# A change to a kernel

A Trainium2 kernel in raw Bass. Each change is traced through the code before it is run; then its result is given, and at the end why.

## The inputs

From the reference program:

~~~python
kernel_name = 'mk_flamingo_gated_d1_seqx_r8_87c24e'
~~~

The reference program's inputs, by name, type and shape:

~~~text
x: float32 [4, 512, 128]
ctx_2048: float32 [4, 77, 256]
mask_BxS2_if0: int32 [4, 77]
g_xattn: float32 [1]
g_ffn: float32 [1]
L0_xattn_W_in: float32 [128, 128]
L0_xattn_b_in: float32 [128]
L0_xattn_g_res: float32 [128]
L0_xattn_g_init: float32 [256]
L0_ffn_norm_gamma: float32 [128]
L0_ffn_slot_norm_gamma: float32 [128]
L0_ffn_slot_embeds: float32 [8, 64, 128]
L0_ffn_w1: float32 [8, 128, 512]
L0_ffn_b1: float32 [8, 512]
L0_ffn_w2: float32 [8, 512, 128]
L0_ffn_b2: float32 [8, 128]
~~~

## The kernel

This version passes the check below. Parts that the changes do not touch are left out, as marked.

~~~python
from contextlib import ExitStack
import numpy as np
import concourse.bass as bass
from concourse import mybir
F32 = mybir.dt.float32
BF16 = mybir.dt.bfloat16
F32R = mybir.dt.float32r
I32 = mybir.dt.int32
ALU = mybir.AluOpType
ACT = mybir.ActivationFunctionType
AX = mybir.AxisListType
P = 128
B, N, D = 4, 512, 128
NT = N // P
PL, DG = 77, 256
E, S = 8, 64
ES = E * S
ET = ES // P
HID = 4 * D
HT = HID // P
BS = B * S
LN_EPS = 1e-5
RMS_EPS = 1e-5
DEPOOL_EPS = 0.001
NORM_FLOOR = 1e-12
VROWS = E * HT + E + 3
V_B2, V_GRES, V_NG, V_SG = E * HT, E * HT + E, E * HT + E + 1, E * HT + E + 2
C_ID = 0
C_DEC = C_ID + P
C_TRI = C_DEC + PL + 1
C_Q = C_TRI + PL
C_BLK = C_Q + 1
C_SEL = C_BLK + B * B
C_ROWS = C_SEL + B
C_GINIT = C_ROWS + D
C_GATES = C_GINIT + D
C_ALL = C_GATES + 2
# ... lines 38 to 52 left out
def flamingo_kernel(nc, x, ctx_in, lens, W_in, b_in, slot_embeds, w1, w2, small, out):
    with ExitStack() as stack:
        def sb(name, shape, dt=F32):
            return stack.enter_context(nc.sbuf_tensor(name, shape, dt))
        def ps(name, shape=(P, 512)):
            return stack.enter_context(nc.psum_tensor(name, list(shape), F32))
        def sem(name):
            return stack.enter_context(nc.semaphore(name))
        cst = sb("cst", [P, C_ALL])
        ident = cst[:, C_ID:C_ID + P]
        x_sb = sb("x_sb", [P, B, N])
        x1 = sb("x1", [P, B, N])
        y_sb = x_sb
        cols = sb("cols", [P, VROWS])
        iota = sb("iota", [PL, N])
        tanh_g = sb("tanh_g", [P, 2])
        gn_gs = sb("gn_gs", [P, 1])
        W_sb = sb("W_sb", [P, D])
        WT = sb("WT", [P, D])
        slot_raw = sb("slot_raw", [P, ET, D])
        slot_sq = sb("slot_sq", [P, D])
        slot_ss = sb("slot_ss", [P, ET])
        slot_n = sb("slot_n", [P, ET, D])
        snT = sb("snT", [P, ES])
        snT_hi = sb("snT_hi", [P, ES], F32R)
        snT_lo = sb("snT_lo", [P, ES], F32R)
        ctx_sb = sb("ctx_sb", [PL, B, DG])
        ctx_sq = sb("ctx_sq", [PL, DG])
        ctx_ss = sb("ctx_ss", [PL, B])
        patch = sb("patch", [PL + 1, B, D])
        depool = sb("depool", [PL + 1, B, D])
        lens_i = sb("lens_i", [PL, B], I32)
        lens_f = sb("lens_f", [PL, B])
        bound_w = sb("bound_w", [PL, B])
        bound = sb("bound", [PL, B])
        hits = sb("hits", [PL, B, N], BF16)
        blk_bf = sb("blk_bf", [PL, B, B], BF16)
        ones_bf = sb("ones_bf", [B, PL + 1], BF16)
        bound_row = sb("bound_row", [B, N])
        cap = sb("cap", [B, N])
        count = sb("count", [B, N])
        plug_blk = sb("plug_blk", [B, B, N], BF16)
        onehot = sb("onehot", [PL + 1, N])
        half_neg = sb("half_neg", [P, NT * B])
        stats1 = sb("stats1", [P, B * NT, 6])
        mv1 = sb("mv1", [P, B * NT, 2])
        var1 = sb("var1", [P, B * NT])
        c1 = sb("c1", [P, B * NT])
        stats2 = sb("stats2", [P, NT, 6])
        mv2 = sb("mv2", [P, NT, 2])
        floor2 = sb("floor2", [P, NT])
# ... lines 104 to 110 left out
        zs = sb("zs", [P, B, NT, D + 1])
        zT_hi = sb("zT_hi", [P, NT, P], F32R)
        zT_lo = sb("zT_lo", [P, NT, P], F32R)
        logits0 = sb("logits0", [P, ES])
        cmax = sb("cmax", [P, ES])
        nmD = sb("nmD", [P, ET])
        nm_rows = sb("nm_rows", [P, ES])
        nmC = sb("nmC", [P, NT])
        sumC = sb("sumC", [P, NT])
        rD = sb("rD", [P, ET])
        rC = sb("rC", [P, B, NT])
        scC = sb("scC", [P, B, NT])
        Dn = sb("Dn", [P, NT, ES])
        C = sb("C", [P, NT, ES])
        CT = sb("CT", [P, B, ET, N])
        slots_sb = sb("slots_sb", [P, ET, D])
        slotsT = sb("slotsT", [P, E, B, S])
        w1_sb = sb("w1_sb", [P, E, HID])
        w2_sb = sb("w2_sb", [P, E, HT, D])
        h = sb("h", [P, 2, HT, BS])
        eoT = sb("eoT", [P, B, ES])
        eo = sb("eo", [P, ET, B, D])
        pL = [ps(f"pL{i}") for i in range(4)]
        pT = [ps(f"pT{i}") for i in range(2)]
        pM = ps("pM")
        pR = ps("pR")
        ld = {k: sem("ld_" + k) for k in ("small", "W", "slots", "ctx", "bin", "lens")}
        ld_x = [sem(f"ld_x{b}") for b in range(B)]
        ld_w = [sem(f"ld_w{e}") for e in range(E)]
        st_y = sem("st_y")
        s_half = sem("s_half")
        s_cap = sem("s_cap")
        s_bf = sem("s_bf")
        s_lensf = sem("s_lensf")
        s_cum = sem("s_cum")
        s_bound = sem("s_bound")
        s_hits = sem("s_hits")
        s_cnt = sem("s_cnt")
        s_plug = sem("s_plug")
        s_count = sem("s_count")
        s_colsp = sem("s_colsp")
        s_cols = sem("s_cols")
# ... lines 153 to 178 left out
        t_out = sem("t_out")
# ... lines 180 to 203 left out
        slotsT_ready = sem("slotsT_ready")
# ... lines 205 to 218 left out
        PER_TURN = NT + 2
        FIRST = 3 + NT
        HALF = NT // 2
        def t_hT(c):
            return FIRST + PER_TURN * (c - 2), 1
        def t_zT(c):
            return FIRST + PER_TURN * (c - 2) + 4, 1
        def t_C(b, i, ahead):
            if i == NT - 1:
                if ahead > 1:
                    return FIRST + PER_TURN * b + 1, 0
                u = FIRST + PER_TURN * (B - 2) + (0 if ahead else NT)
            else:
                if ahead:
                    return FIRST + PER_TURN * (b - 1) + (2, 3, 5)[i], (1, 0, 0)[i]
                u = FIRST + PER_TURN * (b - 1) + 1 + i
            return u, u % 2
        T2 = t_C(B - 1, NT - 1, 0)[0] + 1
        @block.sync
        def _(sp):
            sp.dma_start(x_sb[:, 0, :], x[0].rearrange("(p t) d -> p (t d)", t=NT)).then_inc(ld_x[0], 16)
            sp.dma_start(cst[:], small).then_inc(ld["small"], 16)
            sp.dma_start(W_sb[:], W_in).then_inc(ld["W"], 16)
            sp.dma_start(slot_raw[:], slot_embeds.rearrange("e s d -> (e s) d").rearrange("(j p) d -> p j d", p=P)).then_inc(ld["slots"], 16)
            for b in range(1, B):
                sp.dma_start(x_sb[:, b, :], x[b].rearrange("(p t) d -> p (t d)", t=NT)).then_inc(ld_x[b], 16)
            for e in range(E):
                sp.dma_start(w1_sb[:, e, :], w1[e]).then_inc(ld_w[e], 16)
                sp.dma_start(w2_sb[:, e, :, :], w2[e].rearrange("(j p) d -> p j d", p=P)).then_inc(ld_w[e], 16)
            for b in range(B):
                sp.wait_ge(y_ready, b + 1)
                sp.dma_start(out[b].rearrange("(p t) d -> p (t d)", t=NT), y_sb[:, b, :]).then_inc(st_y, 16)
            sp.wait_ge(st_y, 16 * B)
        @block.gpsimd
        def _(pool):
            nc.gpsimd.memset(half_neg[:], -0.5).then_inc(s_half, 1)
            nc.gpsimd.iota(iota[:], [[1, N]], base=0, channel_multiplier=0,
                           allow_small_or_imprecise_dtypes=True).then_inc(s_iota, 1)
            nc.gpsimd.memset(ms[:], 1.0).then_inc(s_ms, 1)
            nc.gpsimd.memset(ones_bf[:, 0:PL], 1.0).then_inc(s_bf, 1)
            nc.gpsimd.memset(ones_bf[:, PL:], 0.0).then_inc(s_bf, 1)
            pool.wait_ge(ld["lens"], 16)
            nc.gpsimd.tensor_copy(lens_f[:], lens_i[:]).then_inc(s_lensf, 1)
            pool.wait_ge(ld["small"], 16)
            nc.gpsimd.tensor_copy(blk_bf[:], cst[0:PL, C_BLK:C_BLK + B * B].rearrange("p (b c) -> p b c", b=B)).then_inc(s_bf, 1)
            nc.gpsimd.memset(zs[:, :, :, D:], 1.0).then_inc(s_ones, 1)
            def pow_half(dst, src, parts, n):
                return nc.gpsimd.tensor_tensor(dst, src, half_neg[0:parts, 0:n], ALU.pow)
            pool.wait_ge(s_half, 1)
            pool.wait_ge(s_var1, 1)
            pow_half(c1[:, 0:NT], var1[:, 0:NT], P, NT).then_inc(s_c1, 1)
            pool.wait_ge(s_ms0, 1)
            pow_half(rms[0:PL, 0:1], ms[0:PL, 0:1], PL, 1).then_inc(s_rms, 1)
            nc.gpsimd.memset(cap[:], float(PL - 1)).then_inc(s_cap, 1)
            pool.wait_ge(s_msr, 1)
            pow_half(rms[:, 1:], ms[:, 1:], P, B + ET - 1).then_inc(s_rms, 1)
            pool.wait_ge(s_var1, 2)
            pow_half(c1[:, NT:2 * NT], var1[:, NT:2 * NT], P, NT).then_inc(s_c1, 1)
            def second_scale(c):
                pool.wait_ge(var2_ready, c + 1)
                pow_half(c2[:], var2[:], P, NT).then_inc(c2_ready, 1)
            def norm1(c):
                tiles = bass.ds(c * NT, NT)
                mean = mv1[:, tiles, 0:1].broadcast_to([P, NT, D])
                nc.gpsimd.tensor_tensor(z1[:], x_sb[:, c, :].rearrange("p (t d) -> p t d", d=D), mean, ALU.subtract).then_inc(s_centred, 1)
                pool.wait_ge(s_centred, c)
                nc.gpsimd.tensor_tensor(z1[:], z1[:], c1[:, tiles].rearrange("p (t a) -> p t a", a=1).broadcast_to([P, NT, D]), ALU.mult).then_inc(z1_ready, 1)
            def keep_z(c):
                pool.wait_ge(z_ready, c + 1)
                if not isinstance(c, int) or c:
                    pool.wait_ge(zp_ready, c)
                nc.gpsimd.tensor_tensor(zs[:, c, :, 0:D], z[:], zs[:, 0, :, D:].broadcast_to([P, NT, D]), ALU.mult).then_inc(zs_ready, 1)
            def norm2(c):
                pool.wait_ge(zlo_ready, c)
                pool.wait_ge(zs_ready, c)
                pool.wait_ge(mv2_ready, c + 1)
                nc.gpsimd.tensor_tensor(z[:, HALF:, :], x1[:, c, HALF * D:].rearrange("p (t d) -> p t d", d=D),
                                        mv2[:, HALF:, 0:1].broadcast_to([P, NT - HALF, D]), ALU.subtract).then_inc(s_centred2, 1)
                second_scale(c)
                pool.wait_ge(c2_ready, c + 1)
                pool.wait_ge(s_centred2, c)
                nc.gpsimd.tensor_tensor(z[:, HALF:, :], z[:, HALF:, :], c2[:, HALF:].rearrange("p (t a) -> p t a", a=1).broadcast_to([P, NT - HALF, D]),
                                        ALU.mult).then_inc(zp_ready, 1)
            def shift0(b):
                pool.wait_ge(nm_rows_ready, b + 1)
                nc.gpsimd.tensor_tensor(Dn[:, 0, :], logits0[:], nm_rows[:], ALU.add).then_inc(shifted0, 1)
            pool.wait_ge(s_c1, 2)
            norm1(1)
            second_scale(0)
            keep_z(0)
            norm2(1)
            keep_z(1)
            pool.wait_ge(s_var1, 3)
            pow_half(c1[:, 2 * NT:], var1[:, 2 * NT:], P, NT * (B - 2)).then_inc(s_c1, 1)
            pool.wait_ge(s_c1, 3)
            norm1(2)
            def turn(b, more):
                shift0(b)
                norm2(b + 2)
                keep_z(b + 2)
                if more:
                    norm1(b + 3)
            with pool.Fori(0, B - 3) as b:
                turn(b, True)
            turn(B - 3, False)
            shift0(B - 2)
            shift0(B - 1)
        @block.scalar
        def _(act):
            act.dma_start(lens_i[:], lens).then_inc(ld["lens"], 16)
            act.dma_start(ctx_sb[:], ctx_in.rearrange("b p d -> p b d")).then_inc(ld["ctx"], 16)
            act.dma_start(patch[PL:PL + 1, :, :], b_in.rearrange("(a c d) -> a c d", a=1, c=1).broadcast_to([1, B, D])).then_inc(ld["bin"], 16)
            act.wait_ge(ld["ctx"], 16)
            for b in range(B):
                if b:
                    act.wait_ge(s_ctxss, b)
                nc.scalar.activation(ctx_sq[:], ctx_sb[:, b, :], ACT.Square, accum_out=ctx_ss[:, b:b + 1]).then_inc(s_ctxss, 1)
            act.wait_ge(ld["slots"], 16)
            for j in range(ET):
                if j:
                    act.wait_ge(s_slotss, j)
                nc.scalar.activation(slot_sq[:], slot_raw[:, j, :], ACT.Square, accum_out=slot_ss[:, j:j + 1]).then_inc(s_slotss, 1)
            act.wait_ge(ld["small"], 16)
            nc.scalar.activation(tanh_g[:], cst[:, C_GATES:C_GATES + 2], ACT.Tanh).then_inc(s_tanh, 1)
            def copy_out(u, dst, bank):
                act.wait_ge(t_done, u + 1)
                nc.scalar.activation(dst, pT[bank][:].rearrange("p (t q) -> p t q", q=P), ACT.Copy).then_inc(t_out, 1)
            def out_hT(c, use):
                act.wait_ge(a2_done, c)
                copy_out(use[0], hT[:], use[1])
            def out_zT(use):
                copy_out(use[0], zT_hi[:], use[1])
            def exp_C(b, i):
                act.wait_ge(max_done, 4 * b + i + 1)
                nc.scalar.activation(C[:, i, :], pL[i][:], ACT.Exp, bias=nmC[:, i:i + 1], accum_out=sumC[:, i:i + 1]).then_inc(expC_done, 1)
            def exp_D(b, i):
                if i == 0:
                    act.wait_ge(shifted0, b + 1)
                else:
                    act.wait_ge(shifted, (NT - 1) * b + i)
                nc.scalar.activation(Dn[:, i, :], Dn[:, i, :], ACT.Exp).then_inc(expD_done, 1)
            def out_C(b, i, after):
                u, bank = t_C(b, i, after)
                copy_out(u, CT[:, b, :, i * P:(i + 1) * P], bank)
            def keep_logits0(b):
                act.wait_ge(max_done, 4 * b + 1)
                nc.scalar.activation(logits0[:], pL[0][:], ACT.Copy).then_inc(cmax_begun, 1)
            def out_rows(b):
                act.wait_ge(nmT_done, b + 1)
                nc.scalar.activation(nm_rows[:], pR[:], ACT.Copy).then_inc(nm_rows_ready, 1)
            def out_slotsT(b):
                act.wait_ge(slotsT_done, b + 1)
                nc.scalar.activation(slotsT[:, :, b, :], pM[:].rearrange("p (e s) -> p e s", e=E), ACT.Copy,
                                     scale=cols[:, V_NG:V_NG + 1]).then_inc(slotsT_ready, 1)
            def tokens_softmax(c, after):
                exp_C(c, 2)
                out_C(c, 1, after)
                if after:
                    out_zT(t_zT(c + 1))
                exp_C(c, 3)
                out_C(c, 2, after)
            def turn(b, after):
                out_rows(b)
                if after > 1:
                    out_hT(b + 2, t_hT(b + 2))
                out_C(b, NT - 1, after)
                exp_D(b, 0)
                if after:
                    keep_logits0(b + 1)
                    exp_C(b + 1, 0)
                exp_D(b, 1)
                exp_D(b, 2)
                exp_D(b, 3)
                if after:
                    exp_C(b + 1, 1)
                    out_C(b + 1, 0, after - 1)
                    tokens_softmax(b + 1, after - 1)
                out_slotsT(b)
            copy_out(0, hT[:], 0)
            act.wait_ge(s_depp, 1)
            nc.scalar.activation(depool[:, 0, :], pL[3][0:PL + 1, 0:D], ACT.Copy).then_inc(s_dep0, 1)
            act.wait_ge(s_count, 1)
            for b in range(B):
                nc.scalar.activation(plug_blk[:, b, :], count[:], ACT.Relu, scale=cst[0:B, C_SEL + b:C_SEL + b + 1]).then_inc(s_plug, 1)
            out_hT(1, (1, 1))
            act.wait_ge(s_depp, 2)
            nc.scalar.activation(depool[:, 1:, :], pL[3][0:PL + 1, D:].rearrange("p (b d) -> p b d", d=D), ACT.Copy).then_inc(s_dep, 1)
            act.wait_ge(s_gg, 1)
            act.wait_ge(s_snTp, 1)
            nc.scalar.activation(snT[:], pL[2][:], ACT.Copy, scale=gn_gs[:, 0:1]).then_inc(s_snT, 1)
            act.wait_ge(s_snT, 1)
            nc.scalar.activation(snT_hi[:], snT[:], ACT.Copy).then_inc(s_snT, 1)
            out_zT((2, 0))
            keep_logits0(0)
            exp_C(0, 0)
            exp_C(0, 1)
            out_C(0, 0, 2)
            act.wait_ge(s_cols, 1)
            tokens_softmax(0, 2)
            with act.Fori(0, B - 2) as b:
# ... lines 419 to 421 left out
            for e in range(E):
                if e >= 2:
                    act.wait_ge(eoT_done, e - 1)
                for j in range(HT):
                    k = e * HT + j
                    act.wait_ge(h_done, k // 2 + 1)
                    nc.scalar.activation(h[:, e % 2, j, :], pL[(k // 2) % 4][:, (k % 2) * BS:(k % 2 + 1) * BS],
                                         ACT.Gelu, bias=cols[:, k:k + 1]).then_inc(gelu_done, 1)
        @block.vector
        def _(dve):
            steps = [0]
            def step(ins):
                steps[0] += 1
                ins.then_inc(s_dve, 1)
                dve.wait_ge(s_dve, steps[0])
            def mean_var1(b):
                dve.wait_ge(ld_x[b], 16)
                for t in range(NT):
                    last = nc.vector.bn_stats(stats1[:, b * NT + t, :], x_sb[:, b, t * D:(t + 1) * D])
                step(last)
                for t in range(NT):
                    last = nc.vector.bn_aggr(mv1[:, b * NT + t, :], stats1[:, b * NT + t, :])
                step(last)
            def shift_var1(b0, b1_):
                return nc.vector.tensor_scalar(var1[:, b0 * NT:b1_ * NT], mv1[:, b0 * NT:b1_ * NT, 1], 1e-10 / (1 + 1e-5), None, ALU.add)
            def make_onehot(c):
                dve.wait_ge(bc_done, c + 1)
                nc.vector.tensor_scalar(onehot[:], pR[0:PL + 1, :], cst[0:PL + 1, C_Q:C_Q + 1], None, ALU.is_equal).then_inc(onehot_ready, 1)
            def residual1(c):
                dve.wait_ge(a2_done, c + 1)
                nc.vector.scalar_tensor_tensor(x1[:, c, :], pM[:], tanh_g[:, 0:1], x_sb[:, c, :], ALU.mult, ALU.add).then_inc(x1_ready, 1)
            def stats_of_x1(c):
                for t in range(NT):
                    last = nc.vector.bn_stats(stats2[:, t, :], x1[:, c, t * D:(t + 1) * D])
                return last.then_inc(stats2_ready, 1)
            def aggregate():
                for t in range(NT):
                    last = nc.vector.bn_aggr(mv2[:, t, :], stats2[:, t, :])
                last.then_inc(mv2_ready, 1)
            def clamp_var2(c, link):
                dve.wait_ge(mv2_ready, c + 1)
                k = NORM_FLOOR ** 2 / D
                link(nc.vector.tensor_scalar(floor2[:], mv2[:, :, 1], LN_EPS, k, ALU.add, ALU.mult))
                nc.vector.tensor_tensor(var2[:], mv2[:, :, 1], floor2[:], ALU.max).then_inc(var2_ready, 1)
            def zT_rest(use):
                dve.wait_ge(t_out, use[0] + 1)
                nc.vector.tensor_tensor(zT_lo[:].rearrange("d t q -> d (t q)"), pT[use[1]][:],
                                        zT_hi[:].bitcast(F32).rearrange("d t q -> d (t q)"), ALU.subtract).then_inc(zlo_ready, 1)
            def norm2(c, tiles):
                dve.wait_ge(c2_ready, c + 1)
                if not isinstance(c, int) or c:
                    dve.wait_ge(zs_ready, c)
                for t in range(tiles):
                    last = nc.vector.tensor_scalar(z[:, t, :], x1[:, c, t * D:(t + 1) * D], mv2[:, t, 0:1], c2[:, t:t + 1],
                                                   ALU.subtract, ALU.mult)
                return last
            def norm1(c):
                for t in range(NT):
                    last = nc.vector.tensor_scalar(z1[:, t, :], x_sb[:, c, t * D:(t + 1) * D], mv1[:, c * NT + t, 0:1],
                                                   c1[:, bass.ds(c * NT + t, 1)], ALU.subtract, ALU.mult)
                last.then_inc(z1_ready, 1)
            def scale_patches(b0, b1_):
                for b in range(b0, b1_):
                    last = nc.vector.scalar_tensor_tensor(patch[0:PL, b, :], ctx_sb[:, b, 0:D], rms[0:PL, b:b + 1],
                                                          cst[0:PL, C_GINIT:C_GINIT + D], ALU.mult, ALU.mult)
                last.then_inc(s_patch, 1)
            mean_var1(0)
            shift_var1(0, 1).then_inc(s_var1, 1)
            dve.wait_ge(s_cum, 1)
            step(nc.vector.tensor_scalar(bound_w[:], pR[0:PL, 0:B], 1.0, float(N), ALU.is_lt, ALU.mult))
            step(nc.vector.scalar_tensor_tensor(bound[:], pR[0:PL, 0:B], -1.0, bound_w[:], ALU.add, ALU.add))
            dve.wait_ge(s_iota, 1)
            for b in range(B):
                nc.vector.tensor_scalar(hits[:, b, :], iota[:], bound[:, b:b + 1], None, ALU.is_equal).then_inc(s_hits, 1)
            dve.wait_ge(s_ms, 1)
            dve.wait_ge(s_ctxss, 1)
            nc.vector.tensor_scalar(ms[0:PL, 0:1], ctx_ss[:, 0:1], 1.0 / DG, RMS_EPS, ALU.mult, ALU.add).then_inc(s_ms0, 1)
            dve.wait_ge(s_c1, 1)
            norm1(0)
            dve.wait_ge(s_colsp, 1)
            nc.vector.tensor_copy(cols[:], pL[0][:, 0:VROWS]).then_inc(s_cols, 1)
            dve.wait_ge(s_rms, 1)
            scale_patches(0, 1)
            dve.wait_ge(s_cnt, 1)
            step(nc.vector.tensor_scalar(bound_row[:], pR[0:B, :], 1.0, None, ALU.min))
            dve.wait_ge(s_cap, 1)
            nc.vector.tensor_tensor_scan(count[:], bound_row[:], cap[:], -1.0, ALU.add, ALU.min).then_inc(s_count, 1)
            dve.wait_ge(s_cols, 1)
            dve.wait_ge(s_WTp, 1)
            nc.vector.tensor_scalar(WT[:], pL[1][:, 0:D], cols[:, V_GRES:V_GRES + 1], float((1 + 1e-5) ** -0.5), ALU.mult, ALU.mult).then_inc(s_WT, 1)
            dve.wait_ge(s_ctxss, B)
            dve.wait_ge(s_slotss, ET)
            nc.vector.tensor_scalar(ms[0:PL, 1:B], ctx_ss[:, 1:B], 1.0 / DG, RMS_EPS, ALU.mult, ALU.add)
            nc.vector.tensor_scalar(ms[:, B:], slot_ss[:], NORM_FLOOR ** 2, 1.0 / D, ALU.max, ALU.mult).then_inc(s_msr, 1)
            make_onehot(0)
            mean_var1(1)
# ... lines 518 to 520 left out
            for j in range(ET):
                last = nc.vector.tensor_scalar(slot_n[:, j, :], slot_raw[:, j, :], rms[:, B + j:B + j + 1], None, ALU.mult)
            last.then_inc(s_slotn, 1)
            nc.vector.tensor_tensor(gn_gs[:], cols[:, V_NG:V_NG + 1], cols[:, V_SG:V_SG + 1], ALU.mult).then_inc(s_gg, 1)
            dve.wait_ge(s_tanh, 1)
            residual1(0)
# ... lines 527 to 534 left out
            dve.wait_ge(s_snT, 2)
            nc.vector.tensor_tensor(snT_lo[:], snT[:], snT_hi[:].bitcast(F32), ALU.subtract).then_inc(snlo_ready, 1)
            zT_rest((2, 0))
            residual1(1)
# ... lines 539 to 543 left out
            def token_max(b, i):
                dve.wait_ge(logits_done, 4 * b + i + 1)
                return nc.vector.tensor_reduce(nmC[:, i:i + 1], pL[i][:], AX.X, ALU.max, negate=True)
            def slot_max(b, i):
                if i == 1:
                    dve.wait_ge(cmax_begun, b + 1)
                else:
                    dve.wait_ge(max_done, 4 * b + i)
                return nc.vector.tensor_tensor(cmax[:], logits0[:] if i == 1 else cmax[:], pL[i][:], ALU.max).then_inc(max_done, 1)
            def reduce_slot_max(b):
                dve.wait_ge(cmaxT_done, b + 1)
                nc.vector.tensor_reduce(nmD[:], pR[:].rearrange("p (j n) -> p j n", n=P), AX.X, ALU.max, negate=True).then_inc(nm_ready, 1)
            def shift(b, i):
                dve.wait_ge(nm_rows_ready, b + 1)
                nc.vector.tensor_tensor(Dn[:, i, :], pL[i][:], nm_rows[:], ALU.add).then_inc(shifted, 1)
            token_max(0, 0).then_inc(max_done, 1)
            token_max(0, 1)
# ... lines 561 to 571 left out
            LINKS = (1, 1, 2)
            def turn(b, before, after):
                links = [0]
                def link(ins):
                    links[0] += 1
                    ins.then_inc(s_dve, 1)
                    dve.wait_ge(s_dve, before + links[0])
                dve.wait_ge(expC_done, 4 * b + NT)
                nc.vector.reciprocal(rC[:, b, :], sumC[:]).then_inc(rC_ready, 1)
                shift(b, 1)
                if after > 1:
                    make_onehot(b + 2)
                shift(b, 2)
                shift(b, 3)
                if after:
                    token_max(b + 1, 0).then_inc(max_done, 1)
                if after > 1:
                    residual1(b + 2)
                    dve.wait_ge(x1_ready, b + 3)
                if after:
                    token_max(b + 1, 1)
                if after > 1:
                    stats_of_x1(b + 2)
                    dve.wait_ge(stats2_ready, b + 3)
                if after:
                    slot_max(b + 1, 1)
                if after > 1:
                    aggregate()
                    clamp_var2(b + 2, link)
                if after:
                    token_max(b + 1, 2)
                    slot_max(b + 1, 2)
                dve.wait_ge(slots_done, b + 1)
                nc.vector.reciprocal(rD[:, 0:ET - 1], pM[:, 0:(ET - 1) * (D + 1)].rearrange("p (j d) -> p j d", d=D + 1)[:, :, D])
                link(nc.vector.reciprocal(rD[:, ET - 1:], pR[:, D:D + 1]))
                nc.vector.tensor_tensor(slots_sb[:, 0:ET - 1, :], pM[:, 0:(ET - 1) * (D + 1)].rearrange("p (j d) -> p j d", d=D + 1)[:, :, 0:D],
                                        rD[:, 0:ET - 1].rearrange("p (j a) -> p j a", a=1).broadcast_to([P, ET - 1, D]), ALU.mult)
                nc.vector.tensor_scalar(slots_sb[:, ET - 1, :], pR[:, 0:D], rD[:, ET - 1:], None, ALU.mult).then_inc(slots_out, 1)
                if after > 1:
                    norm2(b + 2, HALF).then_inc(z_ready, 1)
                if after:
                    token_max(b + 1, 3)
                    slot_max(b + 1, 3)
                if after > 1:
                    zT_rest(t_zT(b + 2))
                if after:
                    reduce_slot_max(b + 1)
                assert links[0] == LINKS[after], links
            with dve.Fori(0, B - 2) as b:
                turn(b, base + LINKS[2] * b, 2)
            turn(B - 2, base + LINKS[2] * (B - 2), 1)
            turn(B - 1, base + LINKS[2] * (B - 2) + LINKS[1], 0)
            dve.wait_ge(rC_ready, B)
            nc.vector.tensor_scalar(scC[:], rC[:], tanh_g[:, 1:2], None, ALU.mult).then_inc(sc_ready, 1)
            dve.wait_ge(sc_ready, 1)
            def out_eo(i):
                dve.wait_ge(eo_done, i + 1)
                nc.vector.tensor_copy(eo[:, i, :, :], pT[i % 2][:].rearrange("p (b d) -> p b d", b=B)).then_inc(eo_ready, 1)
            for e in range(E):
                if e >= 3 and e % 2:
# ... lines 632 to 634 left out
                nc.vector.tensor_scalar(eoT[:, :, e * S:(e + 1) * S], bank[:, 0:BS].rearrange("p (b s) -> p b s", b=B),
                                        cols[:, V_B2 + e:V_B2 + e + 1], None, ALU.add).then_inc(eoT_ready, 1)
            out_eo(ET - 1)
            for b in range(B):
# ... lines 639 to 644 left out
        def _(pe):
            mm = nc.tensor.matmul
            pe.wait_ge(ld["small"], 16)
            pe.wait_ge(s_lensf, 1)
            mm(pR[0:PL, 0:B], cst[0:PL, C_TRI:C_TRI + PL], lens_f[:], start=True, stop=True).then_inc(s_cum, 1)
            nc.tensor.transpose(pL[0][:, 0:VROWS], cst[0:VROWS, C_ROWS:C_ROWS + D], cst[0:VROWS, C_ID:C_ID + VROWS]).then_inc(s_colsp, 1)
            pe.wait_ge(ld["W"], 16)
            nc.tensor.transpose(pL[1][:, 0:D], W_sb[:], ident).then_inc(s_WTp, 1)
            def transposes(u, bank, srcs, free):
                if free:
                    pe.wait_ge(t_out, u - 1)
                for k, src in enumerate(srcs):
                    last = nc.tensor.transpose(pT[bank][:, k * P:(k + 1) * P], src, ident)
                last.then_inc(t_done, 1)
            def tr_hT(c, use, free=True):
                pe.wait_ge(z1_ready, c + 1)
                transposes(*use, [z1[:, t, :] for t in range(NT)], free)
            def tr_zT(c, use, free=True):
                pe.wait_ge(z_ready, c + 1)
                if not isinstance(c, int) or c:
                    pe.wait_ge(zp_ready, c)
                transposes(*use, [z[:, t, :] for t in range(NT)], free)
            def spread_plug(c):
                mm(pR[0:PL + 1, :], ones_bf[:], plug_blk[:, c, :].rearrange("b (p t) -> b t p", t=NT), start=True, stop=True).then_inc(bc_done, 1)
            def residual_W(c):
                pe.wait_ge(t_out, (t_hT(c) if not isinstance(c, int) or c > 1 else (c, c))[0] + 1)
                for t in range(NT):
                    mm(pM[:, t * D:(t + 1) * D], hT[:, t, :], WT[:], start=(t == 0), stop=False)
            def residual_depool(c):
                pe.wait_ge(onehot_ready, c + 1)
                for t in range(NT):
                    last = mm(pM[:, t * D:(t + 1) * D], onehot[:, t * P:(t + 1) * P], depool[:, c, :], start=False, stop=(t == NT - 1))
                last.then_inc(a2_done, 1)
            def logits(b, i):
                if i and not (isinstance(b, int) and b == 0):
                    pe.wait_ge(shifted, (NT - 1) * (b - 1) + i)
                for n, (a, c) in enumerate(((zT_hi, snT_hi), (zT_lo, snT_hi), (zT_hi, snT_lo))):
                    last = mm(pL[i][:], a[:, i, :], c[:], start=(n == 0), stop=(n == 2))
                last.then_inc(logits_done, 1)
            pe.wait_ge(s_bf, 3)
            for b in range(B):
                pe.wait_ge(s_hits, b + 1)
                last = mm(pR[0:B, :], blk_bf[:, b, :], hits[:, b, :], start=(b == 0), stop=(b == B - 1))
            last.then_inc(s_cnt, 1)
            tr_hT(0, (0, 0), False)
            pe.wait_ge(ld["bin"], 16)
            pe.wait_ge(s_patch, 1)
            mm(pL[3][0:PL + 1, 0:D], cst[0:PL + 1, C_DEC:C_DEC + PL + 1], patch[:, 0, :], start=True, stop=True).then_inc(s_depp, 1)
            pe.wait_ge(s_plug, 1)
            spread_plug(0)
            pe.wait_ge(s_dep0, 1)
# ... lines 696 to 698 left out
            pe.wait_ge(s_patch, 2)
            mm(pL[3][0:PL + 1, D:], cst[0:PL + 1, C_DEC:C_DEC + PL + 1], patch[:, 1:, :].rearrange("p b d -> p (b d)"), start=True, stop=True).then_inc(s_depp, 1)
            pe.wait_ge(s_slotn, 1)
            for j in range(ET):
                last = nc.tensor.transpose(pL[2][:, j * P:(j + 1) * P], slot_n[:, j, :], ident)
            last.then_inc(s_snTp, 1)
            tr_hT(1, (1, 1), False)
            pe.wait_ge(s_plug, B)
            spread_plug(1)
            pe.wait_ge(s_dep, 1)
# ... lines 709 to 713 left out
            def tr_C(b, i, after):
                pe.wait_ge(expC_done, 4 * b + i + 1)
                transposes(*t_C(b, i, after), [C[:, i, j * P:(j + 1) * P] for j in range(ET)], True)
            def tr_cmax(b):
                pe.wait_ge(max_done, 4 * b + NT)
                for j in range(ET):
                    last = nc.tensor.transpose(pR[:, j * P:(j + 1) * P], cmax[:, j * P:(j + 1) * P], ident)
                last.then_inc(cmaxT_done, 1)
            def tr_nm(b):
                pe.wait_ge(nm_ready, b + 1)
                for j in range(ET):
                    last = nc.tensor.transpose(pR[:, j * P:(j + 1) * P], nmD[:, j:j + 1].broadcast_to([P, P]), ident)
                last.then_inc(nmT_done, 1)
            def maxima_and_C(c, after, between):
                tr_C(c, 1, after)
                if after:
                    tr_zT(c + 1, t_zT(c + 1))
                between()
                tr_cmax(c)
                tr_C(c, 2, after)
                if after:
                    pe.wait_ge(zlo_ready, c + 2)
                    logits(c + 1, 0)
                tr_nm(c)
# ... lines 738 to 743 left out
            def turn(b, after):
                def slots(t):
                    pe.wait_ge(expD_done, 4 * b + t + 1)
                    for j in range(ET):
                        dst = pM[:, j * (D + 1):(j + 1) * (D + 1)] if j < ET - 1 else pR[:, 0:D + 1]
                        last = mm(dst, Dn[:, t, j * P:(j + 1) * P], zs[:, b, t, :],
                                  start=(t == 0 and j in (0, ET - 1)), stop=(t == NT - 1 and j >= ET - 2))
                    return last
                def tr_slots():
                    pe.wait_ge(slots_out, b + 1)
                    for j in range(ET):
                        last = nc.tensor.transpose(pM[:, j * P:(j + 1) * P], slots_sb[:, j, :], ident)
                    last.then_inc(slotsT_done, 1)
                if after > 1:
                    tr_hT(b + 2, t_hT(b + 2))
                tr_C(b, NT - 1, after)
                if after > 1:
                    pe.wait_ge(nm_rows_ready, b + 1)
                    spread_plug(b + 2)
                    residual_W(b + 2)
                if after:
                    logits(b + 1, 1)
                if after > 1:
                    residual_depool(b + 2)
                if after:
                    logits(b + 1, 2)
                    logits(b + 1, 3)
                pe.wait_ge(zs_ready, b + 1)
                if after > 1:
                    pe.wait_ge(x1_ready, b + 3)
                else:
                    pe.wait_ge(slotsT_ready, b)
                slots(0)
                slots(1)
                slots(2)
                slots(3).then_inc(slots_done, 1)
                if after:
                    tr_C(b + 1, 0, after - 1)
                    maxima_and_C(b + 1, after - 1, tr_slots)
                else:
                    tr_slots()
            with pe.Fori(0, B - 2) as b:
                turn(b, 2)
            turn(B - 2, 1)
            turn(B - 1, 0)
            def hidden(e):
                pe.wait_ge(ld_w[e], 32)
                for j in range(HT):
                    k = e * HT + j
                    if k % 2 == 0 and k >= 8:
                        pe.wait_ge(gelu_done, k - 6)
                    last = mm(pL[(k // 2) % 4][:, (k % 2) * BS:(k % 2 + 1) * BS], w1_sb[:, e, j * P:(j + 1) * P],
                              slotsT[:, e, :, :].rearrange("d b s -> d (b s)"), start=True, stop=True)
                    if k % 2:
                        last.then_inc(h_done, 1)
            def down(e):
                pe.wait_ge(gelu_done, HT * (e + 1))
                bank = pM if e % 2 == 0 else pR
                if e >= 2:
                    pe.wait_ge(eoT_ready, e - 1)
                for j in range(HT):
                    last = mm(bank[:, 0:BS], w2_sb[:, e, j, :], h[:, e % 2, j, :], start=(j == 0), stop=(j == HT - 1))
                last.then_inc(eoT_done, 1)
            def tr_eo(i):
                pe.wait_ge(eoT_ready, 2 * i + 2)
                if i >= 2:
                    pe.wait_ge(eo_ready, i - 1)
                for b in range(B):
                    last = nc.tensor.transpose(pT[i % 2][:, b * P:(b + 1) * P], eoT[:, b, i * P:(i + 1) * P], ident)
                last.then_inc(eo_done, 1)
            pe.wait_ge(slotsT_ready, B)
            hidden(0)
            pe.wait_ge(t_out, T2)
            for e in range(E):
                if e + 1 < E:
                    hidden(e + 1)
                if e >= 2 and e % 2 == 0:
                    tr_eo(e // 2 - 1)
                down(e)
            tr_eo(ET - 1)
            pe.wait_ge(eo_ready, ET)
            pe.wait_ge(gelu_done, E * HT)
            for b in range(B):
                for t in range(NT):
# ... lines 828 to 830 left out
_INS = ['x', 'ctx_2048', 'mask_BxS2_if0', 'L0_xattn_W_in', 'L0_xattn_b_in', 'L0_ffn_slot_embeds', 'L0_ffn_w1',
        'L0_ffn_w2', 'small']
def kernel(**inputs):
# ... lines 834 to 849 left out
    for name in _INS:
        a = _np.ascontiguousarray(given[name])
        arrays[f"in_{name}"] = a
        args.append(nc.dram_tensor(f"in_{name}", a.shape, _mybir.dt.from_np(a.dtype), kind="ExternalInput").ap())
    y = nc.dram_tensor("out_y", (B, N, D), F32, kind="ExternalOutput").ap()
# ... lines 855 to 858 left out
~~~

## The check

Each version is built for the chip and then run in the instruction-level simulator with its race detector on. The run must end, and the outputs must be finite and agree with the reference within bounds. A version can fail by a data race, a semaphore race, a deadlock, NaN or inf, wrong values, a read of memory that it has not written, or a refusal by the build. The simulator fills memory that was never written with NaN and refuses most reads of bytes that still belong to an earlier tile.

## Change 1, to the kernel above

~~~diff
--- before.py
+++ after.py
@@ -64,19 +64,15 @@
         x1 = sb("x1", [P, B, N])
         y_sb = x_sb
         cols = sb("cols", [P, VROWS])
-        iota = sb("iota", [PL, N])
         tanh_g = sb("tanh_g", [P, 2])
         gn_gs = sb("gn_gs", [P, 1])
         W_sb = sb("W_sb", [P, D])
         WT = sb("WT", [P, D])
-        slot_raw = sb("slot_raw", [P, ET, D])
         slot_sq = sb("slot_sq", [P, D])
         slot_ss = sb("slot_ss", [P, ET])
-        slot_n = sb("slot_n", [P, ET, D])
         snT = sb("snT", [P, ES])
         snT_hi = sb("snT_hi", [P, ES], F32R)
         snT_lo = sb("snT_lo", [P, ES], F32R)
-        ctx_sb = sb("ctx_sb", [PL, B, DG])
         ctx_sq = sb("ctx_sq", [PL, DG])
         ctx_ss = sb("ctx_ss", [PL, B])
         patch = sb("patch", [PL + 1, B, D])
@@ -85,13 +81,8 @@
         lens_f = sb("lens_f", [PL, B])
         bound_w = sb("bound_w", [PL, B])
         bound = sb("bound", [PL, B])
-        hits = sb("hits", [PL, B, N], BF16)
         blk_bf = sb("blk_bf", [PL, B, B], BF16)
         ones_bf = sb("ones_bf", [B, PL + 1], BF16)
-        bound_row = sb("bound_row", [B, N])
-        cap = sb("cap", [B, N])
-        count = sb("count", [B, N])
-        plug_blk = sb("plug_blk", [B, B, N], BF16)
         onehot = sb("onehot", [PL + 1, N])
         half_neg = sb("half_neg", [P, NT * B])
         stats1 = sb("stats1", [P, B * NT, 6])
@@ -123,20 +114,37 @@
         Dn = sb("Dn", [P, NT, ES])
         C = sb("C", [P, NT, ES])
         CT = sb("CT", [P, B, ET, N])
+        iota = CT[0:PL, B - 1, 0, :]
+        bound_row = CT[0:B, B - 1, 1, :]
+        cap = CT[0:B, B - 1, 2, :]
+        count = CT[0:B, B - 1, 3, :]
         slots_sb = sb("slots_sb", [P, ET, D])
-        slotsT = sb("slotsT", [P, E, B, S])
+        slotsT_hi = sb("slotsT_hi", [P, E, B, S], F32R)
+        slotsT_lo = sb("slotsT_lo", [P, E, B, S], F32R)
         w1_sb = sb("w1_sb", [P, E, HID])
+        w1_hi = sb("w1_hi", [P, E, HID], F32R)
+        w1_lo = sb("w1_lo", [P, E, HID], F32R)
         w2_sb = sb("w2_sb", [P, E, HT, D])
-        h = sb("h", [P, 2, HT, BS])
-        eoT = sb("eoT", [P, B, ES])
+        h = C[:].rearrange("p t q -> p (t q)").rearrange("p (u j q) -> p u j q", u=2, j=HT)
+        Dn_flat = Dn[:].rearrange("p t q -> p (t q)")
+        slot_raw = Dn_flat[:, 0:ET * D].rearrange("p (j d) -> p j d", d=D)
+        slot_n = Dn_flat[:, ET * D:2 * ET * D].rearrange("p (j d) -> p j d", d=D)
+        hits = Dn_flat[0:PL, 2 * ET * D:2 * ET * D + B * N // 2].bitcast(BF16).rearrange("p (b n) -> p b n", b=B)
+        eoT = zs[:].rearrange("p b t d -> p (b t d)")[:, 0:B * ES].rearrange("p (b q) -> p b q", b=B)
         eo = sb("eo", [P, ET, B, D])
+        eo_flat = eo[:].rearrange("p j b d -> p (j b d)")
+        ctx_sb = eo_flat[0:PL, 0:B * DG].rearrange("p (b d) -> p b d", b=B)
+        plug_blk = eo_flat[0:B, B * DG:B * DG + B * N // 2].bitcast(BF16).rearrange("p (b n) -> p b n", b=B)
         pL = [ps(f"pL{i}") for i in range(4)]
         pT = [ps(f"pT{i}") for i in range(2)]
         pM = ps("pM")
         pR = ps("pR")
         ld = {k: sem("ld_" + k) for k in ("small", "W", "slots", "ctx", "bin", "lens")}
         ld_x = [sem(f"ld_x{b}") for b in range(B)]
-        ld_w = [sem(f"ld_w{e}") for e in range(E)]
+        ld_w = sem("ld_w")
+        w_hi_ready = sem("w_hi_ready")
+        w_lo_ready = sem("w_lo_ready")
+        slotsT_split = sem("slotsT_split")
         st_y = sem("st_y")
         s_half = sem("s_half")
         s_cap = sem("s_cap")
@@ -239,12 +247,12 @@
             sp.dma_start(x_sb[:, 0, :], x[0].rearrange("(p t) d -> p (t d)", t=NT)).then_inc(ld_x[0], 16)
             sp.dma_start(cst[:], small).then_inc(ld["small"], 16)
             sp.dma_start(W_sb[:], W_in).then_inc(ld["W"], 16)
-            sp.dma_start(slot_raw[:], slot_embeds.rearrange("e s d -> (e s) d").rearrange("(j p) d -> p j d", p=P)).then_inc(ld["slots"], 16)
+            sp.dma_start(slot_raw, slot_embeds.rearrange("e s d -> (e s) d").rearrange("(j p) d -> p j d", p=P)).then_inc(ld["slots"], 16)
             for b in range(1, B):
                 sp.dma_start(x_sb[:, b, :], x[b].rearrange("(p t) d -> p (t d)", t=NT)).then_inc(ld_x[b], 16)
             for e in range(E):
-                sp.dma_start(w1_sb[:, e, :], w1[e]).then_inc(ld_w[e], 16)
-                sp.dma_start(w2_sb[:, e, :, :], w2[e].rearrange("(j p) d -> p j d", p=P)).then_inc(ld_w[e], 16)
+                sp.dma_start(w1_sb[:, e, :], w1[e]).then_inc(ld_w, 16)
+                sp.dma_start(w2_sb[:, e, :, :], w2[e].rearrange("(j p) d -> p j d", p=P)).then_inc(ld_w, 16)
             for b in range(B):
                 sp.wait_ge(y_ready, b + 1)
                 sp.dma_start(out[b].rearrange("(p t) d -> p (t d)", t=NT), y_sb[:, b, :]).then_inc(st_y, 16)
@@ -252,7 +260,7 @@
         @block.gpsimd
         def _(pool):
             nc.gpsimd.memset(half_neg[:], -0.5).then_inc(s_half, 1)
-            nc.gpsimd.iota(iota[:], [[1, N]], base=0, channel_multiplier=0,
+            nc.gpsimd.iota(iota, [[1, N]], base=0, channel_multiplier=0,
                            allow_small_or_imprecise_dtypes=True).then_inc(s_iota, 1)
             nc.gpsimd.memset(ms[:], 1.0).then_inc(s_ms, 1)
             nc.gpsimd.memset(ones_bf[:, 0:PL], 1.0).then_inc(s_bf, 1)
@@ -269,7 +277,7 @@
             pow_half(c1[:, 0:NT], var1[:, 0:NT], P, NT).then_inc(s_c1, 1)
             pool.wait_ge(s_ms0, 1)
             pow_half(rms[0:PL, 0:1], ms[0:PL, 0:1], PL, 1).then_inc(s_rms, 1)
-            nc.gpsimd.memset(cap[:], float(PL - 1)).then_inc(s_cap, 1)
+            nc.gpsimd.memset(cap, float(PL - 1)).then_inc(s_cap, 1)
             pool.wait_ge(s_msr, 1)
             pow_half(rms[:, 1:], ms[:, 1:], P, B + ET - 1).then_inc(s_rms, 1)
             pool.wait_ge(s_var1, 2)
@@ -312,21 +320,29 @@
             pow_half(c1[:, 2 * NT:], var1[:, 2 * NT:], P, NT * (B - 2)).then_inc(s_c1, 1)
             pool.wait_ge(s_c1, 3)
             norm1(2)
+            def split_w1(b):
+                for k in range(2):
+                    pool.wait_ge(w_hi_ready, 2 * b + k + 1)
+                    nc.gpsimd.tensor_tensor(w1_lo[:, 2 * b + k, :], w1_sb[:, 2 * b + k, :], w1_hi[:, 2 * b + k, :].bitcast(F32),
+                                            ALU.subtract).then_inc(w_lo_ready, 1)
             def turn(b, more):
                 shift0(b)
                 norm2(b + 2)
                 keep_z(b + 2)
                 if more:
                     norm1(b + 3)
+                split_w1(b)
             with pool.Fori(0, B - 3) as b:
                 turn(b, True)
             turn(B - 3, False)
             shift0(B - 2)
+            split_w1(B - 2)
             shift0(B - 1)
+            split_w1(B - 1)
         @block.scalar
         def _(act):
             act.dma_start(lens_i[:], lens).then_inc(ld["lens"], 16)
-            act.dma_start(ctx_sb[:], ctx_in.rearrange("b p d -> p b d")).then_inc(ld["ctx"], 16)
+            act.dma_start(ctx_sb, ctx_in.rearrange("b p d -> p b d")).then_inc(ld["ctx"], 16)
             act.dma_start(patch[PL:PL + 1, :, :], b_in.rearrange("(a c d) -> a c d", a=1, c=1).broadcast_to([1, B, D])).then_inc(ld["bin"], 16)
             act.wait_ge(ld["ctx"], 16)
             for b in range(B):
@@ -368,7 +384,7 @@
                 nc.scalar.activation(nm_rows[:], pR[:], ACT.Copy).then_inc(nm_rows_ready, 1)
             def out_slotsT(b):
                 act.wait_ge(slotsT_done, b + 1)
-                nc.scalar.activation(slotsT[:, :, b, :], pM[:].rearrange("p (e s) -> p e s", e=E), ACT.Copy,
+                nc.scalar.activation(slotsT_hi[:, :, b, :], pM[:].rearrange("p (e s) -> p e s", e=E), ACT.Copy,
                                      scale=cols[:, V_NG:V_NG + 1]).then_inc(slotsT_ready, 1)
             def tokens_softmax(c, after):
                 exp_C(c, 2)
@@ -377,10 +393,14 @@
                     out_zT(t_zT(c + 1))
                 exp_C(c, 3)
                 out_C(c, 2, after)
+            def split_w1(b, k):
+                act.wait_ge(ld_w, 16 * 2 * E)
+                nc.scalar.activation(w1_hi[:, 2 * b + k, :], w1_sb[:, 2 * b + k, :], ACT.Copy).then_inc(w_hi_ready, 1)
             def turn(b, after):
                 out_rows(b)
                 if after > 1:
                     out_hT(b + 2, t_hT(b + 2))
+                split_w1(b, 0)
                 out_C(b, NT - 1, after)
                 exp_D(b, 0)
                 if after:
@@ -389,6 +409,7 @@
                 exp_D(b, 1)
                 exp_D(b, 2)
                 exp_D(b, 3)
+                split_w1(b, 1)
                 if after:
                     exp_C(b + 1, 1)
                     out_C(b + 1, 0, after - 1)
@@ -399,7 +420,7 @@
             nc.scalar.activation(depool[:, 0, :], pL[3][0:PL + 1, 0:D], ACT.Copy).then_inc(s_dep0, 1)
             act.wait_ge(s_count, 1)
             for b in range(B):
-                nc.scalar.activation(plug_blk[:, b, :], count[:], ACT.Relu, scale=cst[0:B, C_SEL + b:C_SEL + b + 1]).then_inc(s_plug, 1)
+                nc.scalar.activation(plug_blk[:, b, :], count, ACT.Relu, scale=cst[0:B, C_SEL + b:C_SEL + b + 1]).then_inc(s_plug, 1)
             out_hT(1, (1, 1))
             act.wait_ge(s_depp, 2)
             nc.scalar.activation(depool[:, 1:, :], pL[3][0:PL + 1, D:].rearrange("p (b d) -> p b d", d=D), ACT.Copy).then_inc(s_dep, 1)
@@ -492,7 +513,7 @@
             step(nc.vector.scalar_tensor_tensor(bound[:], pR[0:PL, 0:B], -1.0, bound_w[:], ALU.add, ALU.add))
             dve.wait_ge(s_iota, 1)
             for b in range(B):
-                nc.vector.tensor_scalar(hits[:, b, :], iota[:], bound[:, b:b + 1], None, ALU.is_equal).then_inc(s_hits, 1)
+                nc.vector.tensor_scalar(hits[:, b, :], iota, bound[:, b:b + 1], None, ALU.is_equal).then_inc(s_hits, 1)
             dve.wait_ge(s_ms, 1)
             dve.wait_ge(s_ctxss, 1)
             nc.vector.tensor_scalar(ms[0:PL, 0:1], ctx_ss[:, 0:1], 1.0 / DG, RMS_EPS, ALU.mult, ALU.add).then_inc(s_ms0, 1)
@@ -503,9 +524,9 @@
             dve.wait_ge(s_rms, 1)
             scale_patches(0, 1)
             dve.wait_ge(s_cnt, 1)
-            step(nc.vector.tensor_scalar(bound_row[:], pR[0:B, :], 1.0, None, ALU.min))
+            step(nc.vector.tensor_scalar(bound_row, pR[0:B, :], 1.0, None, ALU.min))
             dve.wait_ge(s_cap, 1)
-            nc.vector.tensor_tensor_scan(count[:], bound_row[:], cap[:], -1.0, ALU.add, ALU.min).then_inc(s_count, 1)
+            nc.vector.tensor_tensor_scan(count, bound_row, cap, -1.0, ALU.add, ALU.min).then_inc(s_count, 1)
             dve.wait_ge(s_cols, 1)
             dve.wait_ge(s_WTp, 1)
             nc.vector.tensor_scalar(WT[:], pL[1][:, 0:D], cols[:, V_GRES:V_GRES + 1], float((1 + 1e-5) ** -0.5), ALU.mult, ALU.mult).then_inc(s_WT, 1)
@@ -616,6 +637,9 @@
                     zT_rest(t_zT(b + 2))
                 if after:
                     reduce_slot_max(b + 1)
+                dve.wait_ge(slotsT_ready, b + 1)
+                nc.vector.scalar_tensor_tensor(slotsT_lo[:, :, b, :], pM[:].rearrange("p (e s) -> p e s", e=E), cols[:, V_NG:V_NG + 1],
+                                               slotsT_hi[:, :, b, :].bitcast(F32), ALU.mult, ALU.subtract).then_inc(slotsT_split, 1)
                 assert links[0] == LINKS[after], links
             with dve.Fori(0, B - 2) as b:
                 turn(b, base + LINKS[2] * b, 2)
@@ -760,10 +784,10 @@
                 if after > 1:
                     pe.wait_ge(nm_rows_ready, b + 1)
                     spread_plug(b + 2)
+                if after:
+                    logits(b + 1, 1)
+                if after > 1:
                     residual_W(b + 2)
-                if after:
-                    logits(b + 1, 1)
-                if after > 1:
                     residual_depool(b + 2)
                 if after:
                     logits(b + 1, 2)
@@ -772,7 +796,7 @@
                 if after > 1:
                     pe.wait_ge(x1_ready, b + 3)
                 else:
-                    pe.wait_ge(slotsT_ready, b)
+                    pe.wait_ge(slotsT_split, b)
                 slots(0)
                 slots(1)
                 slots(2)
@@ -787,13 +811,14 @@
             turn(B - 2, 1)
             turn(B - 1, 0)
             def hidden(e):
-                pe.wait_ge(ld_w[e], 32)
+                pe.wait_ge(w_lo_ready, e + 1)
                 for j in range(HT):
                     k = e * HT + j
                     if k % 2 == 0 and k >= 8:
                         pe.wait_ge(gelu_done, k - 6)
-                    last = mm(pL[(k // 2) % 4][:, (k % 2) * BS:(k % 2 + 1) * BS], w1_sb[:, e, j * P:(j + 1) * P],
-                              slotsT[:, e, :, :].rearrange("d b s -> d (b s)"), start=True, stop=True)
+                    for n, (a, c) in enumerate(((w1_hi, slotsT_hi), (w1_hi, slotsT_lo), (w1_lo, slotsT_hi))):
+                        last = mm(pL[(k // 2) % 4][:, (k % 2) * BS:(k % 2 + 1) * BS], a[:, e, j * P:(j + 1) * P],
+                                  c[:, e, :, :].rearrange("d b s -> d (b s)"), start=(n == 0), stop=(n == 2))
                     if k % 2:
                         last.then_inc(h_done, 1)
             def down(e):
@@ -811,7 +836,7 @@
                 for b in range(B):
                     last = nc.tensor.transpose(pT[i % 2][:, b * P:(b + 1) * P], eoT[:, b, i * P:(i + 1) * P], ident)
                 last.then_inc(eo_done, 1)
-            pe.wait_ge(slotsT_ready, B)
+            pe.wait_ge(slotsT_split, B)
             hidden(0)
             pe.wait_ge(t_out, T2)
             for e in range(E):
~~~

### Trace

1. The diff in order.
- Standalone `iota`, `slot_raw`, `slot_n`, `ctx_sb`, `hits`, `bound_row`, `cap`, `count`, `plug_blk` go. They become views of `CT[..., B-1, ...]`, `Dn` and `eo`.
- `h` views `C`; `eoT` views `zs`.
- `slotsT` becomes `slotsT_hi`/`slotsT_lo` in F32R; `w1_hi` and `w1_lo` are new.
- `ld_w` becomes one semaphore; `w_hi_ready`, `w_lo_ready`, `slotsT_split` are new.
- Pool and ACT each gain a `split_w1`; `out_slotsT` writes the hi part.
- DVE gains a `slotsT_lo` instruction reading `pM` at the end of each turn.
- PE: `logits(b+1,1)` moves ahead of `residual_W(b+2)`; two waits change to `slotsT_split`; `hidden` waits `w_lo_ready` and issues three matmuls per block.

2. Space per partition. Removed: iota 2048, slot_raw 2048, slot_n 2048, ctx_sb 4096, hits 4096, bound_row+cap+count 6144, plug_blk 4096, slotsT 8192, h 8192, eoT 8192 = 49152 bytes. Added: slotsT_hi/lo 16384, w1_hi/lo 2·8·512·4 = 32768, together 49152. Net zero, so the space the passing version had still suffices. Eight `ld_w` semaphores go and four new names come.

3. View bounds. `Dn_flat` has 2048 floats: slot_raw 0–511, slot_n 512–1023, hits 1024–2047 (2048 bf16 values). `eo_flat` has 2048: ctx_sb 0–1023, plug_blk 1024–2047. `zs` has 4·4·129 = 2064 floats and eoT needs 2048. `C` has 2048 and `h` needs 2·4·256 = 2048. All fit and the early views do not overlap one another.

4. Can `Dn` be overwritten while early data is live? The first writers are Pool `shift0(0)` and DVE `shift(0,1)`, both behind `nm_rows_ready` ≥ 1. That follows ACT `out_rows(0)`, behind PE `tr_nm(0)`. PE has by then done the `hits` matmuls and the `slot_n` transposes in its order; ACT did the `slot_raw` squares earlier on its queue; DVE's `slot_n` fed `s_slotn`. Closed by `dve.wait_ge(nm_rows_ready, b + 1)` and Pool's equal wait.

5. `CT[:, 3]`: the first writer is ACT `out_C(3, 0)` in turn 2. `count` is read by ACT itself long before, and its results feed PE through `s_plug`. `iota`, `cap` and `bound_row` are read by DVE ahead of `s_count`, which ACT awaits. No overlap.

6. `eo`: DVE writes it after `eo_done` ≥ 1. PE's last `spread_plug` precedes that transpose on its queue. ACT's reads of ctx_sb are covered by `s_ctxss` ≥ B, and the patch reads, DVE's own, by `s_patch` ≥ 2, which PE awaits before that transpose. Ordered.

7. `eoT` on `zs`: the first DVE write needs `eoT_done` ≥ 1, posted by PE after `slots(3)` of turn 3. Pool's last `keep_z(3)` was awaited by PE through `zs_ready`. `h` on `C`: Gelu waits `h_done`, posted after PE's `tr_C(3,3)`; the Trainium skill states that matmuls start and complete in program order. Both close.

8. New reader of `pM`: `slotsT_lo` follows `dve.wait_ge(slotsT_ready, b + 1)`, so the ACT read has finished and no ACT/DVE collision in the bank occurs. Which PE write comes next?
- Turn 1 (b=1): `residual_W(3)`. Its `t_out` wait covers ACT only, not DVE. Now `logits(2,1)` stands in front and waits `shifted` ≥ 3·1+1 = 4. That fourth increment is DVE `shift(1,1)`, queued after `slotsT_lo(0)`; the vector queue is strict FIFO. The moved hunk supplies this ordering.
- Turn 0: no earlier slots exist.
- Turn 2: no residual; `slots(0)` waits `slotsT_split` ≥ 2, the `slotsT_lo(1)` instruction.
- Turn 3: `slotsT_split` ≥ 3. Tail: `slotsT_split` ≥ 4 before `hidden(0)`, hence before `down(0)`.
Every write is ordered after the read.

9. Does moving the logits disturb anything? `logits(b+1,1)` writes `pL[1]`, released by the same shift wait; `zT_hi`/`zT_lo` for b+1 were ready for `logits(b+1,0)`. The `logits_done` order is unchanged, and `residual_W` still precedes `residual_depool` in `pM`.

10. Deadlock through DVE's new end-of-turn wait? ACT reaches `out_slotsT(0)` after `exp_C(1,3)` (max_done ≥ 8, from `slot_max(1,3)` in DVE turn 0), `out_zT` for c=2 (PE in turn 0), and `out_C(1,2)`. PE reaches the last after `tr_slots` (`slots_out`) and `tr_cmax`. All the DVE work needed stands before the new wait. PE's later `zlo_ready` ≥ 3 and `nm_ready` also come from earlier DVE lines. No need for DVE turn 1 appears. In turn 3, `slotsT_done` needs only `slots_out`. No cycle.

11. Pool `split_w1(0)` waits `w_hi_ready` 1 and 2. ACT gives the second after `exp_D(0,3)`, which needs `shifted0` ≥ 1 (Pool earlier) and DVE shifts. Pool's `norm1(3)`, needed by ACT turn 1, is ahead of the split. For `split_w1(2)`, `shift0(2)` precedes; ACT turn 2 supplies 5 and 6 before needing `shift0(3)`. `split_w1(3)` needs 7 and 8 from turn 3, after `shift0(3)`. Indices 2b+k cover 0…7 once. ACT's loop tail is left out in part (lines 419 to 421), so the calls of turns 2 and 3 are unseen there.

12. `ld_w`: 16 DMAs × 16 = 256, and ACT's wait is `16 * 2 * E` = 256, the full total, so no partial combination can satisfy it. The Trainium skill warns about shared DMA semaphores for intermediate counts; none is used. The Trainium skill does not give a ceiling on the semaphore value. Pool's `w1_sb` read and PE's `w2_sb` read inherit this order through `w_hi_ready` and `w_lo_ready`.

13. Operands. Pool's split has SBUF operands only. DVE's `scalar_tensor_tensor` has one PSUM tensor, one SBUF tensor and a pointer scalar, shapes [128,8,64]. Hi and lo are written as F32R, in the form of `snT_hi`/`snT_lo`. Pool producing F32R is new; no rule against it is stated. `hidden` uses F32R for both operands.

14. Values: hi·hi + hi·lo + lo·hi omits only lo·lo. The groups set start at n=0 and stop at n=2. The second half-bank group starts after the first closes; start clears bits, not data. `w_lo_ready` ≥ e+1 and `slotsT_split` ≥ 4 precede all operand reads.

15. Forecast: no fault is met. The riskiest new access is DVE's read of `pM` for `slotsT_lo` against `residual_W` in turn 1. It is closed by `pe.wait_ge(shifted, (NT - 1) * (b - 1) + i)` inside the moved logits. Residual doubt lies in the 256 count and Pool's F32R output.

Verdict before the run: it passes the check (chance of passing: 87 in 100).

### Result

The version passed the check.

## Why change 1 passed

A near version failed with a data race:

~~~text
PsumBankConflict: PSUM bank conflict (core 0): PE WRITE(pM) and the earlier DVE READ(pM) both use PSUM bank 6, partitions 0-31, and nothing orders them: the earlier instruction is DVE instruction #134 and engine PE is only synchronized with DVE instructions through #133.
[cut]
~~~

From that version to this one:

~~~diff
--- before.py
+++ after.py
@@ -785,8 +785,8 @@
                     pe.wait_ge(nm_rows_ready, b + 1)
                     spread_plug(b + 2)
+                if after:
+                    logits(b + 1, 1)
+                if after > 1:
                     residual_W(b + 2)
-                if after:
-                    logits(b + 1, 1)
-                if after > 1:
                     residual_depool(b + 2)
                 if after:
~~~

The weakest place is the new DVE read of `pM` that writes `slotsT_lo` at the end of each turn. In turn 1, `residual_W(3)` is the next PE write to `pM`.

In this version `logits(b + 1, 1)` comes first. For b = 1 it waits for `shifted` ≥ 3·1 + 1 = 4. Turn 0 gives three increments, so the fourth comes from `shift(1, 1)`, which DVE issues after the turn-0 `slotsT_lo` instruction. The Trainium skill (PSUM page) gives the vector queue as strict FIFO, so passing that wait puts the read in the past.

The near version issued `residual_W` before the logits. PE's latest link to DVE was then `nm_rows_ready` ≥ 2, which goes back through `tr_nm(1)` to `reduce_slot_max(1)`, the DVE instruction just before the new read. This fits the message: PE is synchronized through #133, and DVE #134 reads `pM`. That #133 is `reduce_slot_max(1)` and #134 the `slotsT_lo` read is likely; the message gives the buffer, bank, partitions, engines and DVE numbers, but not the operations. The `t_out` wait of `residual_W` covers ACT copies, none of which follows that read.

The deciding rule is that two engines touching one PSUM bank and quadrant must be ordered. It comes from the message and the skill's PSUM page.

On a chip. No chip run of this version is shown, and a pass in the simulator leaves that open.

The trace in hindsight. The forecast was right. Step 8 decided it: it took turn 1, noted that the `t_out` wait of `residual_W(3)` does not cover DVE, and found that the moved `logits(2,1)` waits for `shifted` ≥ 4. The near run confirms that the position of this wait is what matters.

The space totals, 49152 bytes each way, and the count 256 hold on recount.

The pass settles, for the build and the simulator, the doubts about a semaphore value of 256 and a Pool output in F32R. Step 11 left the ACT loop tail open because its lines are left out. Step 7's "the first DVE write needs `eoT_done` ≥ 1" also rested on left-out lines.

To carry over. When a new instruction on another engine reads a PSUM bank late in a loop turn, find the next PE write to that bank in the following turn and check that a wait before it reaches past the new read, not merely the instruction in front of it.
